# A change to a kernel

A Trainium2 kernel in Tile. Each change is traced through the code before it is run; then its result is given, and at the end why.

## The inputs

From the reference program:

~~~python
kernel_name = 'mk_conv_attn_hybrid_d2_conv_nchw128_c3f0bf'
~~~

The reference program's inputs, by name, type and shape:

~~~text
x: float32 [4, 128, 64, 64]
L0_conv_Wq: float32 [2, 4, 32, 128]
L0_conv_Wk: float32 [2, 4, 32, 128]
L0_conv_Wv: float32 [2, 4, 32, 128]
L0_conv_Wo: float32 [2, 4, 128, 32]
L0_conv_cpe_w: float32 [128, 1, 3, 3]
L0_conv_cpe_b: float32 [128]
L0_conv_ln_g: float32 [1, 128, 1, 1]
L0_conv_ln_b: float32 [1, 128, 1, 1]
L1_attn_W: float32 [384, 128]
L1_attn_b: float32 [384]
L1_ffn_W: float32 [128, 128]
L1_ffn_V: float32 [128, 128]
L1_ffn_gamma: float32 [128]
L1_ffn_beta: float32 [128]
~~~

## The kernel

This version passes the check below. Parts that the changes do not touch are left out, as marked.

~~~python
import math
from contextlib import ExitStack
import concourse.bass as bass
import concourse.tile as tile
from concourse import mybir
from concourse.masks import make_identity
from concourse._compat import with_exitstack
F32 = mybir.dt.float32
BF16 = mybir.dt.bfloat16
AF = mybir.ActivationFunctionType
ALU = mybir.AluOpType
AX = mybir.AxisListType
PSUM = bass.MemoryType.PSUM
P = 128
B, H, W = 4, 64, 64
T = H * W
WS = 16
NB = H // WS
WT = WS * WS
BR, HEADS, HD = 2, 4, 32
KR = 2
BLOCKS = ((0, 6, 0), (6, 10, 4), (10, 16, 8))
BAND = WS * W
NCH = BAND // P
BIG = 1.0e30
LAM = 0.5
SEGS = 128
SEG = T // SEGS
NH = 2 * NB
HSEGS = SEGS // NH
WARM = 11
TOL = 5e-7
TINY, HUGE = 1e-30, 1e30
QROWS = 4
NQT = WS // QROWS
QT = QROWS * WS
QKEY0 = (0, 2, 6, 8)
@with_exitstack
def conv_attn_hybrid(ctx: ExitStack, tc: tile.TileContext, ins: dict, out: bass.AP):
    nc = tc.nc
    fast = ExitStack()
    const = fast.enter_context(tc.tile_pool(name="const", bufs=1))
    dram = fast.enter_context(tc.tile_pool(name="dram", bufs=1, space=bass.MemoryType.DRAM))
    dram4 = fast.enter_context(tc.tile_pool(name="dram4", bufs=4, space=bass.MemoryType.DRAM))
    resd = [dram.tile([P, 2 * NB, BAND // 2], F32, name=f"resd{b}") for b in range(B)]
    def loaded(name, shape, dt=F32, src=None, eng=None):
        t = const.tile(shape, dt, name=name)
        (eng or nc.sync).dma_start(t, ins[name] if src is None else src)
        return t
    ident = const.tile([P, P], F32, name="ident")
    make_identity(nc, ident)
    ones = const.tile([P, P], F32, name="ones")
    nc.vector.memset(ones, 1.0)
    zeros = const.tile([P, P], BF16, name="zeros")
    nc.vector.memset(zeros, 0.0)
    causal = const.tile([P, P], F32, name="causal")
# ... lines 57 to 66 left out
    mhalf = const.tile([P, NCH], F32, name="mhalf")
    nc.vector.memset(mhalf, -0.5)
    ln_g = loaded("ln_g", [P, 1], eng=nc.scalar)
    ln_b = loaded("ln_b", [P, 1], eng=nc.scalar)
    cpe_w = loaded("cpe_w", [P, 9], eng=nc.scalar)
    cpe_b = loaded("cpe_b", [P, 1], eng=nc.scalar)
    wqT = loaded("wqT", [P, BR * P], eng=nc.scalar)
    wkT = loaded("wkT", [P, BR * P], eng=nc.scalar)
    wvT = loaded("wvT", [P, BR * P], eng=nc.scalar)
    mask_k = loaded("mask_k", [P, P], BF16, eng=nc.scalar)
    mask_q = loaded("mask_q", [P, BR * WT], BF16, eng=nc.scalar)
    pad_c = loaded("pad_c", [P, 16], eng=nc.scalar)
    woT = loaded("woT", [P, BR, P], eng=nc.scalar)
    awT = loaded("awT", [P, 3 * P], eng=nc.scalar)
    ab = loaded("ab", [P, 3], eng=nc.scalar)
    abv = loaded("abv", [P, P], src=ins["abv"].partition_broadcast(P), eng=nc.scalar)
    fwT = loaded("fwT", [P, P], eng=nc.scalar)
    fvT = loaded("fvT", [P, P], eng=nc.scalar)
    gamma = loaded("gamma", [P, 1], eng=nc.scalar)
    beta = loaded("beta", [P, 1], eng=nc.scalar)
    nc.vector.tensor_scalar(cpe_w[:, 4:5], cpe_w[:, 4:5], 1.0, None, ALU.add)
    rect = math.sqrt(1.0 + LAM * LAM * (BR - 1))
    nc.vector.tensor_scalar(woT[:, 0], woT[:, 0], 1.0 / rect, None, ALU.mult)
    nc.vector.tensor_scalar(woT[:, 1], woT[:, 1], LAM / rect, None, ALU.mult)
    ab1 = const.tile([P, 2], F32, name="ab1")
    nc.vector.tensor_scalar(ab1, ab[:, :2], 1.0, None, ALU.add)
    dmax = const.tile([P, 16], F32, name="dmax")
    nc.vector.memset(dmax, 1.0)
    dmin = const.tile([P, 16], F32, name="dmin")
    nc.vector.memset(dmin, 1.0)
    v1s = []
    for i in range(2):
        t = const.tile([P, 4, P + 1], F32, name=f"v1_{i}")
        nc.vector.memset(t, 1.0)
        v1s.append(t)
    stats = const.tile([P, B * T // 512, 6], F32, name="stats")
    wx = const.tile([P, B, NH, SEG, HSEGS], F32, name="wx")
    main = ExitStack()
    p1 = main.enter_context(tc.tile_pool(name="p1", bufs=1))
    p2 = main.enter_context(tc.tile_pool(name="p2", bufs=2))
    p3 = main.enter_context(tc.tile_pool(name="p3", bufs=3))
    px = main.enter_context(tc.tile_pool(name="px", bufs=3))
    p6 = main.enter_context(tc.tile_pool(name="p6", bufs=6))
    ps = main.enter_context(tc.tile_pool(name="ps", bufs=8, space=PSUM))
    class InOrder:
        def __init__(self, engine):
            self.engine = engine
        def __getattr__(self, name):
            op = getattr(self.engine, name)
            return lambda *a, **k: tc.keep_in_program_order(op(*a, **k))
    pe, dve, act, pool = map(InOrder, (nc.tensor, nc.vector, nc.scalar, nc.gpsimd))
    def bank():
        return ps.tile([P, 512], F32, tag="bank", name="bank")
    def run(g):
        for _ in g:
            pass
    bands = [(b, wi) for b in range(B) for wi in range(NB)]
    scale = HD ** -0.5
    def measured(pieces, eps):
        n = len(pieces)
        st = p3.tile([P, 4, 6], F32, tag="st", name="st")
        mv = p3.tile([P, 4, 2], F32, tag="mv", name="mv")
        for j, piece in enumerate(pieces):
            dve.bn_stats(st[:, j, :], piece)
        for j in range(n):
            dve.bn_aggr(mv[:, j, :], st[:, j, :])
        rs = p3.tile([P, 4], F32, tag="rs", name="rs")
        pool.tensor_scalar(rs[:, :n], mv[:, :n, 1], eps, 1.0, ALU.add, ALU.mult)
        pool.tensor_tensor(rs[:, :n], rs[:, :n], mhalf[:, :n], ALU.pow)
        return pieces, mv, rs
    def normed(found, tiles, tag):
        pieces, mv, rs = found
        xn = tiles.tile([P, 4, P], F32, tag=tag, name=tag)
        for j, piece in enumerate(pieces):
            dve.tensor_scalar(
                xn[:, j, :], piece, mv[:, j, 0:1], rs[:, j : j + 1], ALU.subtract, ALU.mult
            )
        return xn
    def turned(xn, j0, n):
        tps = bank()
        for j in range(n):
            pe.transpose(tps[:, j * P : (j + 1) * P], xn[:, j0 + j, :], ident)
        return tps
    xin = {}
    ypads = {}
    y2s = {}
    heads = {}
    def load_head(n):
        b, wi = bands[n]
        heads[n] = p1.tile([P, P], F32, tag="head", name="head")
        nc.sync.dma_start(heads[n], ins["xt"][b, wi, :, 0, :])
    def load(n):
        b, wi = bands[n]
        xin[n] = p3.tile([P, NCH, P], F32, tag="xin", name="xin")
        nc.sync.dma_start(xin[n], ins["xt"][b, wi])
    def padded(n):
        if n not in ypads:
            ypads[n] = p2.tile([P, WS + 2, W + 2], F32, tag="ypad", name="ypad")
        return ypads[n]
    def norm_rows(n):
        b, wi = bands[n]
        y = padded(n)
        below = wi < NB - 1
        first, end = (0 if wi == 0 else 1), NCH + below
        def evict(dst, src):
            act.activation(dst, src, AF.Identity, bias=ln_b, scale=ln_g)
        groups = [(0, 4), (4, 8), (8, 9)] if wi == 0 else [(1, 5), (5, end)]
        found = None
        for g in range(len(groups) + 1):
            if g:
                j0, j1 = groups[g - 1]
                xn = normed(found, p2, "xf")
            if g < len(groups):
                found = measured(
                    [xin[n][:, j, :] if j < NCH else heads.pop(n + 1) for j in range(*groups[g])],
                    1e-6,
                )
            if g:
                rows = turned(xn, 0, j1 - j0)[:, : (j1 - j0) * P]
                rows = rows.rearrange("p (r w) -> p r w", w=W)
                k1 = min(2 * j1 + 1, WS + 2)
                evict(y[:, 2 * j0 + 1 : k1, 1 : W + 1], rows[:, : k1 - 2 * j0 - 1, :])
                if j1 > NCH:
                    evict(padded(n + 1)[:, 1:3, 1 : W + 1], rows[:, 2 * (NCH - j0) :, :])
            yield
        ks = slice(1, WS + 1 + below)
        pool.tensor_copy(y[:, ks, 0:1], y[:, ks, 1:2])
        pool.tensor_copy(y[:, ks, W + 1 :], y[:, ks, W : W + 1])
        if wi == 0:
            pool.tensor_copy(y[:, 0, :], y[:, 1, :])
        if below:
            pool.tensor_copy(padded(n + 1)[:, 0, :], y[:, WS, :])
        else:
            pool.tensor_copy(y[:, WS + 1, :], y[:, WS, :])
    def taps(y2, y, c0, width):
        for tap in range(9):
            dy, dx = divmod(tap, 3)
            src = y[:, dy : dy + WS, c0 + dx : c0 + dx + width]
            if tap == 0:
                act.activation(y2, src, AF.Identity, bias=cpe_b, scale=cpe_w[:, 0:1])
            else:
                dve.scalar_tensor_tensor(
                    y2, src, cpe_w[:, tap : tap + 1], y2, ALU.mult, ALU.add
                )
            if tap % 8:
                yield
    def convolve_first():
        y = ypads.pop(0)
        for half in range(2):
            y2w = p2.tile([P, 2, WT], F32, tag="y2w", name="y2w")
            for k in range(2):
                y2 = y2w[:, k, :].rearrange("p (r c) -> p r c", c=WS)
                run(taps(y2, y, (2 * half + k) * WS, WS))
            y2s[0, half] = y2w
    def convolve(n, half):
        y = ypads[n] if half == 0 else ypads.pop(n)
        y2 = p2.tile([P, WS, 2 * WS], F32, tag="y2", name="y2")
        yield from taps(y2, y, half * 2 * WS, 2 * WS)
        y2w = p2.tile([P, 2, WT], F32, tag="y2w", name="y2w")
        act.copy(
            y2w.rearrange("p n (r c) -> p n r c", c=WS),
            y2.rearrange("p r (n c) -> p n r c", c=WS),
        )
        y2s[n, half] = y2w
    def window_inputs(w, n, wj):
        y2 = y2s[n, wj // 2][:, wj % 2, :]
        for name, wT in (("q", wqT), ("k", wkT)):
            pps = bank()
            for br in range(BR):
                pe.matmul(
                    pps[:, br * WT : (br + 1) * WT],
                    wT[:, br * P : (br + 1) * P],
                    y2,
                    start=True,
                    stop=True,
                )
            w[name] = p2.tile([P, BR * WT], F32, tag=name, name=name)
            act.copy(w[name], pps)
            yield
        vps = bank()
        v_sb = p2.tile([P, 3, BR * P], F32, tag="v_sb", name="v_sb")
        for e in range(2):
            pe.matmul(
                vps[:, e * 256 : (e + 1) * 256],
                y2[:, e * P : (e + 1) * P],
                wvT,
                start=True,
                stop=True,
            )
        act.copy(v_sb[:, 0::2, :], vps.rearrange("p (e t) -> p e t", e=2))
        nc.sync.dma_start(v_sb[:64, 1, :], v_sb[64:, 0, :])
        nc.sync.dma_start(v_sb[64:, 1, :], v_sb[:64, 2, :])
        w["v"] = v_sb
        yield
    pieces = [(br, n) for br in range(BR) for n in range(len(BLOCKS))]
    def spans(br, n):
        r0, r1, key0 = BLOCKS[n]
        return slice(br * WT + r0 * WS, br * WT + r1 * WS), br * WT + key0 * WS
    def logits(w):
        sps = [bank() for _ in range(HEADS)]
        for h in range(HEADS):
            rows = slice(h * HD, (h + 1) * HD)
            pe.matmul(sps[h], mask_k[rows], mask_q[rows], start=True, stop=False)
        for br, n in pieces:
            cols, k0 = spans(br, n)
            for h in range(HEADS):
                rows = slice(h * HD, (h + 1) * HD)
                pe.matmul(
                    sps[h][:, cols],
                    w["k"][rows, k0 : k0 + P],
                    w["q"][rows, cols],
                    start=False,
                    stop=(br, n) == pieces[-1],
                )
        for h in range(HEADS):
            es = p2.tile([P, BR * WT], F32, tag=f"es{h}", name=f"es{h}")
            act.activation(es, sps[h], AF.Exp, scale=scale)
            w["es", h] = es
    def weighted(w):
        ops, dps = bank(), bank()
        for h in range(HEADS):
            rows = slice(h * HD, (h + 1) * HD)
            pe.matmul(dps[rows], ones[:, :HD], w["es", h], start=True, stop=True)
        den = p1.tile([P, BR * WT], F32, tag="den", name="den")
        act.copy(den, dps)
        dc = p2.tile([P, 16], F32, tag="dc", name="dc")
        nc.sync.dma_start(dc, den[::HD, :])
        yield
        for br, n in pieces:
            cols, _ = spans(br, n)
            for h in range(HEADS):
                rows = slice(h * HD, (h + 1) * HD)
                c0 = br * P + h * HD
                pe.matmul(
                    ops[rows, cols],
                    w["v"][:, n, c0 : c0 + HD],
                    w["es", h][:, cols],
                    start=(br, n) == pieces[0],
                    stop=(br, n) == pieces[-1],
                )
        o_sb = p1.tile([P, BR * WT], F32, tag="o_sb", name="o_sb")
        act.copy(o_sb, ops)
        dve.tensor_tensor(dc, dc, pad_c, ALU.add)
        rc = p2.tile([P, 16], F32, tag="rc", name="rc")
        dve.reciprocal(rc, dc)
        dve.tensor_tensor(dmax, dmax, dc, ALU.max)
        dve.tensor_tensor(dmin, dmin, dc, ALU.min)
        rd = dram4.tile([HEADS, BR * WT], F32, tag="rd", name="rd")
        nc.sync.dma_start(rd.rearrange("h (a e) -> (h a) e", e=16), rc)
        rden = p1.tile([P, BR * WT], F32, tag="rden", name="rden")
        nc.sync.dma_start(rden, rd.unsqueeze(1).to_broadcast([HEADS, HD, BR * WT]))
        w["o"], w["rden"] = o_sb, rden
        yield
    oTs = {}
    def scaled(n, wj, w):
        if wj == 0:
            oTs[n] = p1.tile([P, BR, WS, W], F32, tag="oT", name="oT")
        pool.tensor_tensor(
            oTs[n][:, :, :, wj * WS : (wj + 1) * WS],
            w["o"].rearrange("p (a r c) -> p a r c", a=BR, c=WS),
            w["rden"].rearrange("p (a r c) -> p a r c", a=BR, c=WS),
            ALU.mult,
        )
    states = {}
    class Half:
        def __init__(self, n, s):
            self.n, self.s = n, s
            self.b, self.hb = bands[n][0], 2 * bands[n][1] + s
    def output0(h):
        oT = oTs[h.n].rearrange("p a r c -> p a (r c)")
        h.x = px.tile([P, 4, P], F32, tag="x1", name="x1")
        yps = bank()
        for j in range(4):
            t = slice((4 * h.s + j) * P, (4 * h.s + j + 1) * P)
            for br in range(BR):
# ... lines 342 to 347 left out
                )
        dve.tensor_tensor(
            h.x,
            yps.rearrange("p (j c) -> p j c", c=P),
# ... lines 352 to 354 left out
        if h.s == 1:
            del oTs[h.n], xin[h.n]
    def measure(h):
        h.found = measured([h.x[:, j, :] for j in range(4)], 1e-5)
    def norm(h):
        h.xn = normed(h.found, p3, "xn")
    def turn(h):
        h.xl = p2.tile([P, 512], F32, tag="xl", name="xl")
        act.copy(h.xl, turned(h.xn, 0, 4))
    def feature(h, m):
        zps = bank()
        pe.matmul(zps, awT[:, m * P : (m + 1) * P], h.xl, start=True, stop=True)
        low = p2.tile([P, 512], F32, tag="low", name="low")
        act.activation(low, zps, AF.Exp, bias=ab[:, m : m + 1])
        f = p2.tile([P, 512], F32, tag=f"f{m}", name=f"f{m}")
        dve.tensor_scalar(low, low, 1.0, None, ALU.min)
        dve.scalar_tensor_tensor(f, zps, ab1[:, m : m + 1], low, ALU.add, ALU.max)
        return f
    def queries(h):
        h.qT = feature(h, 0)
    def keys(h):
        h.kT = feature(h, 1)
    def values(h):
# ... lines 378 to 386 left out
        h.v1 = v1s[h.s]
        dve.tensor_tensor(
            h.v1[:, :, :P],
            vvps.rearrange("p (j d) -> p j d", d=P),
# ... lines 391 to 393 left out
    def turn_keys(h):
        tps = bank()
        for j in range(4):
            pe.transpose(tps[:, j * P : (j + 1) * P], h.kT[:, j * P : (j + 1) * P], ident)
        h.k1 = p2.tile([P, 512], F32, tag="k1", name="k1")
        act.copy(h.k1, tps)
    def scores(h):
        aps = bank()
        for j in range(4):
            c = slice(j * P, (j + 1) * P)
            pe.matmul(aps[:, c], h.kT[:, c], h.qT[:, c], start=True, stop=True)
        h.aT = p2.tile([P, 4, P], F32, tag="aT", name="aT")
        dve.tensor_tensor(
            h.aT,
            aps.rearrange("p (j d) -> p j d", d=P),
            causal.unsqueeze(1).to_broadcast([P, 4, P]),
            ALU.mult,
        )
    def accumulate(h):
        h.states = [states.get(h.b)]
        for e in range(2):
# ... lines 415 to 421 left out
            for d in ds:
                new = p6.tile([P, P + 1], F32, tag="state", name="state")
                if h.states[-1] is None:
                    dve.tensor_copy(new, d)
                else:
                    dve.tensor_tensor(new, h.states[-1], d, ALU.add)
                h.states.append(new)
        states[h.b] = h.states.pop()
    def attend(h, e):
        nps = bank()
# ... lines 432 to 444 left out
        rd = p3.tile([P, 2, 1], F32, tag="rd", name="rd")
        dve.tensor_scalar(rd, nv[:, :, P:], 1e-6, None, ALU.add)
        dve.reciprocal(rd, rd)
        for i in range(2):
            x = h.x[:, 2 * e + i, :]
            dve.scalar_tensor_tensor(x, nv[:, i, :P], rd[:, i, :], x, ALU.mult, ALU.add)
    def keep(h):
        rs = p1.tile([P, SEG, HSEGS], F32, tag="rs_o", name="rs_o")
        act.copy(rs, turned(h.x, 0, 4).rearrange("p (k s) -> p s k", s=SEG))
        nc.sync.dma_start(resd[h.b][:, h.hb], rs.rearrange("p s k -> p (s k)"))
    def turn_last(h):
        h.xl = p2.tile([P, 512], F32, tag="xl2", name="xl2")
        act.copy(h.xl, turned(h.xn, 0, 4))
    def product(h):
        wps = bank()
        pe.matmul(wps, fwT, h.xl, start=True, stop=True)
        act.copy(wx[:, h.b, h.hb], wps.rearrange("p (k s) -> p s k", s=SEG))
        dve.bn_stats(
            stats[:, h.b * NH + h.hb, :], wx[:, h.b, h.hb].rearrange("p s k -> p (s k)")
        )
    def layer1(n, last):
        a, c = Half(n, 0), Half(n, 1)
        y, z = last
        order = [
            (keep, z), (norm, z), None,
            (product, y), None,
            (output0, a), (measure, a), None,
            (turn_last, z), None,
            (output0, c), (norm, a), (measure, c), None,
            (turn, a), None,
            (product, z), (norm, c), None,
            (queries, a), None,
            (keys, a), None,
            (turn, c), None,
            (values, a), None,
            (queries, c), None,
            (scores, a), None,
            (keys, c), None,
            (turn_keys, a), None,
            (values, c), None,
            (accumulate, a), None,
            (turn_keys, c), None,
            (attend, a, 0), None,
            (attend, a, 1), (measure, a), None,
            (scores, c), (keep, a), (norm, a), None,
            (accumulate, c), None,
            (turn_last, a), (attend, c, 0), None,
            (attend, c, 1), (measure, c), None,
        ]
        for what in order:
            if what is None:
                yield
            elif what[1] is not None:
                what[0](*what[1:])
        halves[n] = a, c
    halves = {}
    def layer1_end(y, z):
        norm(z)
        product(y)
        yield
        keep(z)
        turn_last(z)
        yield
        product(z)
    places = [(n, wj) for n in range(len(bands)) for wj in range(NB)]
    def front(n):
        yield from norm_rows(n)
        if bands[n][1]:
            yield
        for half in range(2):
            yield from convolve(n, half)
            yield
    load(0)
    load_head(1)
    load(1)
    run(norm_rows(0))
    convolve_first()
    windows = {0: {}}
    run(window_inputs(windows[0], 0, 0))
    ahead, behind = iter(()), iter(())
    steps = {4, 7, 8, 9, *range(11, 24), 0, 1, 2}
    def between(i, gap):
        nonlocal ahead
        next(behind, None)
        if i < len(places):
            n, wj = places[i]
            if 6 * wj + gap in steps:
                next(ahead, None)
            if (wj, gap) == (0, 2):
                run(ahead)
                ahead = front(n + 1) if n + 1 < len(bands) else iter(())
    for i in range(len(places) + 2):
        if i < len(places):
            n, wj = places[i]
            if wj == 0 and n + 1 < len(bands) and bands[n + 1][1] < NB - 1:
                load_head(n + 2)
            logits(windows[i])
        if 2 <= i:
            m, wjm = places[i - 2]
            scaled(m, wjm, windows.pop(i - 2))
            if wjm == NB - 1:
                run(behind)
                behind = layer1(m, halves.pop(m - 1, (None, None)))
        between(i, 0)
        if i < len(places) and wj == 1 and n + 2 < len(bands):
            load(n + 2)
        sums = weighted(windows[i - 1]) if 1 <= i <= len(places) else iter(())
        for gap in (1, 2):
            next(sums, None)
            between(i, gap)
        run(sums)
        inputs = iter(())
        if i + 1 < len(places):
            windows[i + 1] = {}
            inputs = window_inputs(windows[i + 1], *places[i + 1])
        for gap in (3, 4, 5):
            next(inputs, None)
            between(i, gap)
        run(inputs)
    run(behind)
    run(layer1_end(*halves.pop(len(bands) - 1)))
    main.close()
    sp = fast.enter_context(tc.tile_pool(name="sp", bufs=1))
    rec = ExitStack()
    ring = rec.enter_context(tc.tile_pool(name="ring", bufs=3))
    ps_r = rec.enter_context(tc.tile_pool(name="ps_r", bufs=3, space=PSUM))
    ps_m = rec.enter_context(tc.tile_pool(name="ps_m2", bufs=2, space=PSUM))
    res = sp.tile([P, B, NH, SEG, HSEGS], F32, name="res")
# ... lines 573 to 576 left out
    mv = sp.tile([P, 2], F32, name="mv")
    nc.vector.bn_aggr(mv, stats.rearrange("p n s -> p (n s)"))
    sc = sp.tile([P, 1], F32, name="sc")
    nc.gpsimd.tensor_scalar(sc, mv[:, 1:2], 1e-5, 1.0, ALU.add, ALU.mult)
    nc.gpsimd.tensor_tensor(sc, sc, mhalf[:, :1], ALU.pow)
    nc.vector.tensor_tensor(sc, sc, gamma, ALU.mult)
    shift = sp.tile([P, 1], F32, name="shift")
    nc.vector.tensor_tensor(shift, mv[:, 0:1], sc, ALU.mult)
    nc.vector.tensor_tensor(shift, beta, shift, ALU.subtract)
    NG = 2
    GB = B // NG
    GC = GB * SEGS
    def seeded(g, s):
        bk = ps_r.tile([P, 512], F32, tag=f"bank{g}", name=f"bank{g}")
        nc.vector.tensor_scalar(
            bk[:, :GC].rearrange("p (b n k) -> p b n k", n=NH, k=HSEGS),
            wx[:, g * GB : (g + 1) * GB, :, s, :],
            sc,
            shift,
            ALU.mult,
            ALU.add,
        )
        return bk[:, :GC]
    idle = sp.tile([P, 1], F32, name="idle")
    nc.scalar.activation(idle, ones[:, :1], AF.Sigmoid)
    for g in range(NG):
        for _ in range(3):
            bk = ps_r.tile([P, 512], F32, tag=f"bank{g}", name=f"bank{g}")
# ... lines 605 to 607 left out
    warm = [sp.tile([P, GB, SEGS + 1], F32, name=f"warm{g}") for g in range(NG)]
    spare = [sp.tile([P, GB, SEGS + 1], F32, name=f"spare{g}") for g in range(NG)]
    for g in range(NG):
        nc.gpsimd.memset(warm[g][:, :, 0:1], 0.0)
    for s in range(SEG - WARM, SEG):
        for g in range(NG):
            z = seeded(g, s)
            now, was = (warm[g], spare[g]) if (SEG - 1 - s) % 2 == 0 else (spare[g], warm[g])
            if s > SEG - WARM:
                nc.tensor.matmul(
# ... lines 618 to 623 left out
    for s in range(SEG):
        ys = ring.tile([P, B * SEGS], F32, tag="ys", name="ys")
# ... lines 626 to 631 left out
        ot = ring.tile([P, B, NH, HSEGS], F32, tag="ot", name="ot")
# ... lines 633 to 636 left out
    okc = sp.tile([P, NG + 1], F32, name="okc")
    for g in range(NG):
        d = sp.tile([P, GB, SEGS], F32, tag="d", name="d", bufs=2)
# ... lines 640 to 648 left out
    okp = ps_m.tile([P, 512], F32, tag="bank", name="bank")
    nc.tensor.matmul(okp[:1, : NG + 1], ones[:, :1], okc, start=True, stop=True)
    oks = sp.tile([1, 1], F32, name="oks")
    nc.vector.tensor_reduce(oks, okp[:1, : NG + 1], AX.X, ALU.add)
    bad = sp.tile([1, 1], mybir.dt.int32, name="bad")
# ... lines 654 to 660 left out
def general(ctx: ExitStack, tc: tile.TileContext, ins: dict, out: bass.AP):
    nc = tc.nc
    const = ctx.enter_context(tc.tile_pool(name="gconst", bufs=1))
    ident = const.tile([P, P], F32, name="ident")
    make_identity(nc, ident)
    ident16 = const.tile([P, P], BF16, name="ident16")
    nc.vector.tensor_copy(ident16, ident)
    ones = const.tile([P, P], F32, name="ones")
    nc.vector.memset(ones, 1.0)
    mean_col = const.tile([P, 1], F32, name="mean_col")
    nc.vector.memset(mean_col, 1.0 / P)
    center = const.tile([P, P], F32, name="center")
    nc.vector.tensor_scalar(center, ident, -1.0 / P, None, ALU.add)
    causal = const.tile([P, P], F32, name="causal")
# ... lines 675 to 684 left out
    eps6 = const.tile([P, 1], F32, name="eps6")
    nc.vector.memset(eps6, 1e-6)
    eps5 = const.tile([P, 1], F32, name="eps5")
    nc.vector.memset(eps5, 1e-5)
    def loaded(name, shape, dt=F32, src=None, eng=None):
        t = const.tile(shape, dt, name=name)
        (eng or nc.sync).dma_start(t, ins[name] if src is None else src)
        return t
    wqT = loaded("wqT", [P, BR * P])
    wkT = loaded("wkT", [P, BR * P])
    wvT = loaded("wvT", [P, BR * P])
    ln_b = loaded("ln_b", [P, 1])
    ln_g = loaded("ln_g", [P, P], src=ins["ln_g"].rearrange("p o -> (p o)").partition_broadcast(P))
    cpe_w = loaded("cpe_w", [P, 9])
    cpe_b = loaded("cpe_b", [P, 1])
    band = const.tile([P, NQT, 4, P], BF16, name="band")
# ... lines 701 to 703 left out
    pad_top = loaded("pad_top", [P, NQT], eng=nc.scalar)
    woT = loaded("woT", [P, 2, P], src=ins["wo2T"], eng=nc.scalar)
    awT = loaded("awT", [P, 3 * P], eng=nc.scalar)
    ab = loaded("ab", [P, 3], eng=nc.scalar)
    abv = loaded("abv", [P, P], src=ins["abv"].partition_broadcast(P), eng=nc.scalar)
    fwT = loaded("fwT", [P, P], eng=nc.scalar)
    fvT = loaded("fvT", [P, P], eng=nc.scalar)
    gamma = loaded("gamma", [P, 1], eng=nc.scalar)
    beta = loaded("beta", [P, 1], eng=nc.scalar)
    nc.vector.tensor_scalar(cpe_w[:, 4:5], cpe_w[:, 4:5], 1.0, None, ALU.add)
    rect = math.sqrt(1.0 + LAM * LAM * (BR - 1))
    nc.vector.tensor_scalar(woT[0:64], woT[0:64], 1.0 / rect, None, ALU.mult)
    nc.vector.tensor_scalar(woT[64:128], woT[64:128], LAM / rect, None, ALU.mult)
    qbd = []
    for i in range(2):
        t = const.tile([P, BR, NQT, HEADS, QT], F32, name=f"qbd{i}")
        nc.gpsimd.memset(t, 0.0)
        qbd.append(t)
    res = const.tile([P, B, T], F32, name="res")
    rs3 = const.tile([P, B, T // P], F32, name="rs3")
    stats = const.tile([P, B * T // 512, 6], F32, name="stats")
    awTc = const.tile([P, 3 * P], F32, name="awTc")
    fwTc = const.tile([P, P], F32, name="fwTc")
    fwc = const.tile([P, P], F32, name="fwc")
    main = ExitStack()
    p2 = main.enter_context(tc.tile_pool(name="g_p2", bufs=2))
    p3 = main.enter_context(tc.tile_pool(name="g_p3", bufs=3))
    ps_s = main.enter_context(tc.tile_pool(name="g_ps_s", bufs=2, space=PSUM))
    ps_t = main.enter_context(tc.tile_pool(name="g_ps_t", bufs=2, space=PSUM))
    ps_m = main.enter_context(tc.tile_pool(name="g_ps_m", bufs=4, space=PSUM))
    def bank(pool=ps_m, tag="bank"):
        return pool.tile([P, 512], F32, tag=tag, name=tag)
# ... lines 736 to 743 left out
    def spread(rstd, n, rows, pool):
        diag = pool.tile([P, 512], F32, tag="diag", name="diag")
        for j in range(n):
            nc.gpsimd.tensor_scalar(
                diag[:, j * P : (j + 1) * P], ident, rstd[j], 1.0, ALU.mult, ALU.mult
            )
        bc = bank()
        nc.tensor.matmul(bc[:, : n * P], rows, diag[:, : n * P], start=True, stop=True)
        return bc
    def rstd_of(vps, rstd, n, eps):
        std = p2.tile([P, 16], F32, tag="std", name="std")
        nc.scalar.activation(std[:, :n], vps[:, :n], AF.Sqrt, bias=eps)
        nc.vector.reciprocal(rstd, std[:, :n])
    def variance(vps, at, src, n, keep=None):
        cps = bank()
        nc.tensor.matmul(cps[:, : n * P], center, src, start=True, stop=True)
        if keep is not None:
            nc.vector.tensor_copy(keep, cps[:, : n * P])
        sq = p2.tile([P, 512], F32, tag="sq", name="sq")
        nc.scalar.activation(sq[:, : n * P], cps[:, : n * P], AF.Square)
# ... lines 764 to 771 left out
    def norm_band(b, wi):
        x_t = p2.tile([P, WS + 2, W], F32, tag="x_t", name="x_t")
# ... lines 774 to 778 left out
        if hi < r1:
            nc.sync.dma_start(x_t[:, WS + 1 :, :], ins["x"][b, :, H - 1 : H, :])
        xf = x_t.rearrange("p r w -> p (r w)")
        ypad = p2.tile([P, WS + 2, W + 2], F32, tag="ypad", name="ypad")
        vps = bank()
        xc = p2.tile([P, 3, 384], F32, tag="xc", name="xc")
        for g in range(3):
            variance(vps, 3 * g, xf[:, g * 384 : (g + 1) * 384], 3, keep=xc[:, g, :])
        rstd = p2.tile([P, 16], F32, tag="rstd", name="rstd")
        rstd_of(vps, rstd[:, :9], 9, eps6)
# ... lines 789 to 803 left out
    def window_inputs(wj, ypad, qb):
        y2 = p2.tile([P, WT], F32, tag="y2", name="y2")
        y2v = y2.rearrange("p (r c) -> p r c", c=WS)
        for tap in range(9):
            dy, dx = divmod(tap, 3)
            src = ypad[:, dy : dy + WS, wj * WS + dx : wj * WS + dx + WS]
            if tap == 0:
                nc.vector.tensor_scalar(
                    y2v, src, cpe_w[:, 0:1], cpe_b, ALU.mult, ALU.add
                )
            else:
                nc.vector.scalar_tensor_tensor(
                    y2v, src, cpe_w[:, tap : tap + 1], y2v, ALU.mult, ALU.add
                )
        qps = bank()
        kps = bank()
        for br in range(BR):
            cols = slice(br * WT, (br + 1) * WT)
            nc.tensor.matmul(qps[:, cols], wqT[:, br * P : (br + 1) * P], y2, start=True, stop=True)
            nc.tensor.matmul(kps[:, cols], wkT[:, br * P : (br + 1) * P], y2, start=True, stop=True)
        for h in range(HEADS):
            rows = slice(h * HD, (h + 1) * HD)
            for br in range(BR):
                o, i = qb[rows, br, :, h, :], qps[rows, br * WT : (br + 1) * WT]
                i = i.rearrange("p (a q) -> p a q", q=QT)
                if br == 0:
                    nc.vector.tensor_copy(o, i)
                else:
                    nc.scalar.copy(o, i)
        k_sb = p2.tile([P, BR, WT], F32, tag="k_sb", name="k_sb")
        nc.scalar.copy(k_sb.rearrange("p a t -> p (a t)"), kps)
        v_sb = p2.tile([P, NQT, BR * P], F32, tag="v_sb", name="v_sb")
        for half in range(2):
            vps = bank()
            for e in range(2):
                k0 = QKEY0[2 * half + e] * WS
                nc.tensor.matmul(
                    vps[:, e * 256 : (e + 1) * 256], y2[:, k0 : k0 + P], wvT, start=True, stop=True
                )
            nc.scalar.copy(v_sb[:, 2 * half : 2 * half + 2, :].rearrange("p a t -> p (a t)"), vps)
        den = p2.tile([P, NQT, 4], F32, tag="den", name="den")
        nm = p2.tile([P, NQT, 4], F32, tag="nm", name="nm")
        return dict(qb=qb, k_sb=k_sb, v_sb=v_sb, den=den, nm=nm, attnT=[])
    def attend(w, a):
# ... lines 848 to 852 left out
        for i in range(4):
            br, pr = divmod(i, 2)
            nc.tensor.matmul(
                sps[:, i * P : (i + 1) * P],
# ... lines 857 to 862 left out
        mx = p3.tile([P, 4], F32, tag="mx", name="mx")
# ... lines 864 to 867 left out
        es = p3.tile([P, 4, P], F32, tag="es", name="es")
# ... lines 869 to 878 left out
    def turn(w, es):
        tps = bank(ps_t, "tps")
        for i in range(4):
            nc.tensor.transpose(tps[:, i * P : (i + 1) * P], es[:, i, :], ident)
        at = p3.tile([P, 4, P], F32, tag="at", name="at", bufs=5)
        nc.vector.tensor_copy(at.rearrange("p i q -> p (i q)"), tps)
        w["attnT"].append(at)
    def window_output(b, wi, wj, x_t, w):
        den, nm, v_sb, attnT = w["den"], w["nm"], w["v_sb"], w["attnT"]
        e0 = p2.tile([P, NQT, 4], F32, tag="e0", name="e0")
# ... lines 889 to 894 left out
        for half in range(2):
            aps = bank()
            for e in range(2):
                a = 2 * half + e
                for i in range(4):
                    c0 = e * 256 + i * 64
                    nc.tensor.matmul(
                        aps[:, c0 : c0 + 64],
                        attnT[a][:, i, :],
                        v_sb[:, a, i * 64 : (i + 1) * 64],
# ... lines 905 to 908 left out
            o_sb = p2.tile([P, 8, HD], F32, tag="o_sb", name="o_sb")
            for g in range(2):
                rows = slice(g * 64, (g + 1) * 64)
                r = den[rows, 2 * half : 2 * half + 2, :].rearrange("p a i -> p (a i)")
                nc.vector.tensor_tensor(
                    o_sb[rows],
# ... lines 915 to 918 left out
            for e in range(2):
                a = 2 * half + e
                nc.tensor.transpose(
                    oTps[:, a * P : (a + 1) * P],
# ... lines 923 to 925 left out
        oT = p2.tile([P, 2, NQT, QT], F32, tag="oT", name="oT")
        nc.scalar.copy(oT, oTps.rearrange("p (a g q) -> p g a q", g=2, q=QT))
        yps = bank()
        for g in range(2):
            nc.tensor.matmul(
                yps[:, :WT],
                woT[:, g, :],
                oT[:, g].rearrange("p a q -> p (a q)"),
                start=g == 0,
                stop=g == 1,
            )
        cols = slice(wj * WS, (wj + 1) * WS)
        nc.vector.tensor_tensor(
            res[:, b, wi * BAND : (wi + 1) * BAND].rearrange("p (r c) -> p r c", c=W)[:, :, cols],
            yps[:, :WT].rearrange("p (r c) -> p r c", c=WS),
            x_t[:, 1 : WS + 1, cols],
            ALU.add,
        )
    running = {}
    def linear_attention(b, wi):
# ... lines 946 to 950 left out
        rstd = p2.tile([P, 16], F32, tag="rstd", name="rstd")
        rstd_of(vps, rstd[:, :8], 8, eps5)
        yield
        for s in range(2):
            t0 = wi * BAND + s * 512
            tok = res[:, b, t0 : t0 + 512]
            bc = spread([rstd[:, 4 * s + j : 4 * s + j + 1] for j in range(4)], 4, ones, p2)
            xl = p2.tile([P, 512], F32, tag="xl", name="xl")
            nc.vector.tensor_tensor(xl, tok, bc, ALU.mult)
            qk = []
            for m in range(2):
                zps = bank()
                nc.tensor.matmul(zps, awTc[:, m * P : (m + 1) * P], xl, start=True, stop=True)
                low = p2.tile([P, 512], F32, tag="low", name="low")
                nc.vector.tensor_scalar(low, zps, ab[:, m : m + 1], 0.0, ALU.add, ALU.min)
                f = p2.tile([P, 512], F32, tag=f"f{m}", name=f"f{m}")
# ... lines 967 to 969 left out
                qk.append(f)
            yield
            qT, kT = qk
            v1 = p2.tile([P, 4, P + 1], F32, tag="v1", name="v1")
# ... lines 974 to 988 left out
            )
            yield
            ktps = bank(ps_t, "tps")
            for j in range(4):
                nc.tensor.transpose(ktps[:, j * P : (j + 1) * P], kT[:, j * P : (j + 1) * P], ident)
            k1 = p2.tile([P, 512], F32, tag="k1", name="k1")
# ... lines 995 to 999 left out
            aT = p2.tile([P, 4, P], F32, tag="aT", name="aT")
# ... lines 1001 to 1005 left out
            )
            yield
            yps = bank(ps_t, "tps")
            for j in range(4):
# ... lines 1010 to 1018 left out
                new = p2.tile([P, P + 1], F32, tag="state", name="state")
                if state is None:
                    nc.vector.tensor_copy(new, dps[:, : P + 1])
                else:
                    nc.vector.tensor_tensor(new, state, dps[:, : P + 1], ALU.add)
                state = new
                rd = p3.tile([P, 1], F32, tag="rd", name="rd")
                nc.vector.tensor_scalar(rd, nps[:, P : P + 1], 1e-6, None, ALU.add)
                nc.vector.reciprocal(rd, rd)
                yt = p2.tile([P, P], F32, tag="yt", name="yt")
                nc.vector.tensor_scalar(yt, nps[:, :P], rd, None, ALU.mult)
                nc.tensor.transpose(yps[:, c], yt, ident)
            nc.vector.tensor_tensor(tok, tok, yps, ALU.add)
            yield
        running[b] = state
        vps = bank()
# ... lines 1035 to 1037 left out
        rstd_of(vps, rs3[:, b, 8 * wi : 8 * wi + 8], 8, eps5)
        yield
        for s in range(2):
            t0 = wi * BAND + s * 512
            j0 = 8 * wi + 4 * s
            bc = spread([rs3[:, b, j0 + j : j0 + j + 1] for j in range(4)], 4, ones, p2)
            xl = p2.tile([P, 512], F32, tag="xl", name="xl")
            nc.vector.tensor_tensor(xl, res[:, b, t0 : t0 + 512], bc, ALU.mult)
            wps = bank()
            nc.tensor.matmul(wps, fwTc, xl, start=True, stop=True)
            nc.vector.bn_stats(stats[:, (b * T + t0) // 512, :], wps)
            yield
    bands = [(b, wi) for b in range(B) for wi in range(H // WS)]
    places = [(n, wj) for n in range(len(bands)) for wj in range(W // WS)]
    normed = {0: norm_band(*bands[0])}
    windows = {0: window_inputs(0, normed[0][1], qbd[0])}
    behind = iter(())
    late = None
    for g in range(NQT * len(places) + 1):
        i, a = divmod(g, NQT)
        done = late and (*late, windows[late[0]]["es"])
        if i < len(places):
            attend(windows[i], a)
            late = (i, a)
        if done:
            di, da, es = done
            turn(windows[di], es)
            if da == NQT - 1:
                n, wj = places[di]
                window_output(*bands[n], wj, normed[n][0], windows.pop(di))
                if wj == W // WS - 1:
                    for _ in behind:
                        pass
                    behind = linear_attention(*bands[n])
        if i < len(places):
            n, wj = places[i]
            if a == 1 and wj == 1 and n + 1 < len(bands):
                normed[n + 1] = norm_band(*bands[n + 1])
            if a == 1 and i + 1 < len(places):
                m, wjm = places[i + 1]
                windows[i + 1] = window_inputs(wjm, normed[m][1], qbd[(i + 1) % 2])
            next(behind, None)
    for _ in behind:
        pass
    main.close()
    sp = ctx.enter_context(tc.tile_pool(name="g_sp", bufs=2))
    ps_r = ctx.enter_context(tc.tile_pool(name="g_ps_r", bufs=2, space=PSUM))
    ps_m = ctx.enter_context(tc.tile_pool(name="ps_m2", bufs=2, space=PSUM))
    mv = sp.tile([P, 2], F32, name="mv")
    nc.vector.bn_aggr(mv, stats.rearrange("p n s -> p (n s)"))
    sc = sp.tile([P, 1], F32, name="sc")
    nc.scalar.activation(sc, mv[:, 1:2], AF.Sqrt, bias=eps5)
    nc.vector.reciprocal(sc, sc)
    nc.vector.tensor_tensor(sc, sc, gamma, ALU.mult)
    shift = const.tile([P, 1], F32, name="shift")
    nc.vector.tensor_tensor(shift, mv[:, 0:1], sc, ALU.mult)
    nc.vector.tensor_tensor(shift, beta, shift, ALU.subtract)
    nc.vector.tensor_scalar(fwc, fwc, sc, None, ALU.mult)
    wps = ps_m.tile([P, 512], F32, tag="bank", name="bank")
    nc.tensor.transpose(wps[:, :P], fwc, ident)
    fws = const.tile([P, P], F32, name="fws")
    nc.vector.tensor_copy(fws, wps[:, :P])
    NB = T // P
    def inputs_of(tb):
        diag = sp.tile([P, 512], F32, tag="diag", name="diag")
# ... lines 1103 to 1111 left out
        bc = ps_m.tile([P, 512], F32, tag="bank", name="bank")
        nc.tensor.matmul(bc, ones, diag, start=True, stop=True)
        xl = sp.tile([P, P, B], F32, tag="xl", name="xl")
# ... lines 1115 to 1121 left out
        rps = ps_r.tile([P, P, B], F32, tag="rps", name="rps")
# ... lines 1123 to 1133 left out
    for tb in range(NB):
        rps = nxt
        if tb + 1 < NB:
            nxt = inputs_of(tb + 1)
        ys = sp.tile([P, P, B], F32, tag="ys", name="ys", bufs=3)
# ... lines 1139 to 1145 left out
        ot = sp.tile([P, B, SEG, P // SEG], F32, tag="ot", name="ot")
# ... lines 1147 to 1172 left out
def _masks():
    import numpy as np
    keys = np.zeros((HEADS, HD, P), np.float32)
    for k in range(P):
        keys[:, k // WS, k] = 1.0
        keys[:, 8 + k % WS, k] = 1.0
    queries = np.zeros((HEADS, HD, BR, WT), np.float32)
    pad = np.zeros((1, BR, WT), np.float32)
    for r0, r1, key0 in BLOCKS:
        for q in range(r0 * WS, r1 * WS):
            r, c = divmod(q, WS)
            for i in range(8):
                queries[:, i, :, q] = 0.0 if abs(key0 + i - r) <= KR else -BIG
            for j in range(WS):
                queries[:, 8 + j, :, q] = 0.0 if abs(j - c) <= KR else -BIG
# ... lines 1188 to 1190 left out
    return keys.reshape(P, P), queries.reshape(P, BR * WT), np.tile(pad.reshape(HD, 16), (HEADS, 1))
def kernel(**inputs):
# ... lines 1193 to 1196 left out
    def get(name):
        return np.asarray(inputs[name])
# ... lines 1199 to 1231 left out
    for name, a in arrays.items():
        a = np.ascontiguousarray(a)
        sent[f"in_{name}"] = a
        ins[name] = nc.dram_tensor(
            f"in_{name}", a.shape, mybir.dt.from_np(a.dtype), kind="ExternalInput"
        ).ap()
    out = nc.dram_tensor("out_0", (SEG, P, B, SEGS), F32, kind="ExternalOutput").ap()
# ... lines 1239 to 1243 left out
~~~

## The check

Each version is built for the chip and then run in the instruction-level simulator with its race detector on. The run must end, and the outputs must be finite and agree with the reference within bounds. A version can fail by a data race, a semaphore race, a deadlock, NaN or inf, wrong values, a read of memory that it has not written, or a refusal by the build. The simulator fills memory that was never written with NaN and refuses most reads of bytes that still belong to an earlier tile. Tile gives a tile its slot at its first write; tiles of one tag take their slots in the order in which the code first writes them, while other ready work may be reordered; a deadlock over slots is found when the kernel is built.

## Change 1, to the kernel above

~~~diff
--- before.py
+++ after.py
@@ -124,13 +124,13 @@
     scale = HD ** -0.5
     def measured(pieces, eps):
         n = len(pieces)
-        st = p3.tile([P, 4, 6], F32, tag="st", name="st")
-        mv = p3.tile([P, 4, 2], F32, tag="mv", name="mv")
+        st = p6.tile([P, 4, 6], F32, tag="st", name="st")
+        mv = p6.tile([P, 4, 2], F32, tag="mv", name="mv")
         for j, piece in enumerate(pieces):
             dve.bn_stats(st[:, j, :], piece)
         for j in range(n):
             dve.bn_aggr(mv[:, j, :], st[:, j, :])
-        rs = p3.tile([P, 4], F32, tag="rs", name="rs")
+        rs = p6.tile([P, 4], F32, tag="rs", name="rs")
         pool.tensor_scalar(rs[:, :n], mv[:, :n, 1], eps, 1.0, ALU.add, ALU.mult)
         pool.tensor_tensor(rs[:, :n], rs[:, :n], mhalf[:, :n], ALU.pow)
         return pieces, mv, rs
@@ -173,15 +173,15 @@
         groups = [(0, 4), (4, 8), (8, 9)] if wi == 0 else [(1, 5), (5, end)]
         found = None
         for g in range(len(groups) + 1):
-            if g:
-                j0, j1 = groups[g - 1]
-                xn = normed(found, p2, "xf")
+            before = found
             if g < len(groups):
                 found = measured(
                     [xin[n][:, j, :] if j < NCH else heads.pop(n + 1) for j in range(*groups[g])],
                     1e-6,
                 )
             if g:
+                j0, j1 = groups[g - 1]
+                xn = normed(before, p2, "xf")
                 rows = turned(xn, 0, j1 - j0)[:, : (j1 - j0) * P]
                 rows = rows.rearrange("p (r w) -> p r w", w=W)
                 k1 = min(2 * j1 + 1, WS + 2)
@@ -198,30 +198,26 @@
             pool.tensor_copy(padded(n + 1)[:, 0, :], y[:, WS, :])
         else:
             pool.tensor_copy(y[:, WS + 1, :], y[:, WS, :])
-    def taps(y2, y, c0, width):
+    def taps(y2, y, c0, width, each):
         for tap in range(9):
             dy, dx = divmod(tap, 3)
             src = y[:, dy : dy + WS, c0 + dx : c0 + dx + width]
             if tap == 0:
                 act.activation(y2, src, AF.Identity, bias=cpe_b, scale=cpe_w[:, 0:1])
             else:
-                dve.scalar_tensor_tensor(
-                    y2, src, cpe_w[:, tap : tap + 1], y2, ALU.mult, ALU.add
-                )
-            if tap % 8:
+                dve.scalar_tensor_tensor(y2, src, cpe_w[:, tap : tap + 1], y2, ALU.mult, ALU.add)
+            if tap % each == 0:
                 yield
-    def convolve_first():
-        y = ypads.pop(0)
-        for half in range(2):
-            y2w = p2.tile([P, 2, WT], F32, tag="y2w", name="y2w")
-            for k in range(2):
-                y2 = y2w[:, k, :].rearrange("p (r c) -> p r c", c=WS)
-                run(taps(y2, y, (2 * half + k) * WS, WS))
-            y2s[0, half] = y2w
+    def convolve_first(wj):
+        half, k = divmod(wj, 2)
+        if k == 0:
+            y2s[0, half] = p2.tile([P, 2, WT], F32, tag="y2w", name="y2w")
+        y2 = y2s[0, half][:, k, :].rearrange("p (r c) -> p r c", c=WS)
+        run(taps(y2, ypads[0], wj * WS, WS, 8))
     def convolve(n, half):
         y = ypads[n] if half == 0 else ypads.pop(n)
         y2 = p2.tile([P, WS, 2 * WS], F32, tag="y2", name="y2")
-        yield from taps(y2, y, half * 2 * WS, 2 * WS)
+        yield from taps(y2, y, half * 2 * WS, 2 * WS, 1 + half)
         y2w = p2.tile([P, 2, WT], F32, tag="y2w", name="y2w")
         act.copy(
             y2w.rearrange("p n (r c) -> p n r c", c=WS),
@@ -306,6 +302,7 @@
                 )
         o_sb = p1.tile([P, BR * WT], F32, tag="o_sb", name="o_sb")
         act.copy(o_sb, ops)
+        yield
         dve.tensor_tensor(dc, dc, pad_c, ALU.add)
         rc = p2.tile([P, 16], F32, tag="rc", name="rc")
         dve.reciprocal(rc, dc)
@@ -466,8 +463,8 @@
         a, c = Half(n, 0), Half(n, 1)
         y, z = last
         order = [
-            (keep, z), (norm, z), None,
-            (product, y), None,
+            (keep, z), None,
+            (norm, z), (product, y), None,
             (output0, a), (measure, a), None,
             (turn_last, z), None,
             (output0, c), (norm, a), (measure, c), None,
@@ -486,10 +483,10 @@
             (turn_keys, c), None,
             (attend, a, 0), None,
             (attend, a, 1), (measure, a), None,
-            (scores, c), (keep, a), (norm, a), None,
-            (accumulate, c), None,
-            (turn_last, a), (attend, c, 0), None,
-            (attend, c, 1), (measure, c), None,
+            (scores, c), (keep, a), None,
+            (accumulate, c), (norm, a), None,
+            (attend, c, 0), None,
+            (turn_last, a), (attend, c, 1), (measure, c), None,
         ]
         for what in order:
             if what is None:
@@ -507,32 +504,26 @@
         yield
         product(z)
     places = [(n, wj) for n in range(len(bands)) for wj in range(NB)]
-    def front(n):
-        yield from norm_rows(n)
-        if bands[n][1]:
-            yield
-        for half in range(2):
-            yield from convolve(n, half)
-            yield
+    def front():
+        for n in range(1, len(bands)):
+            yield from norm_rows(n)
+            if bands[n][1]:
+                yield
+            for half in range(2):
+                yield from convolve(n, half)
+                yield
     load(0)
     load_head(1)
     load(1)
     run(norm_rows(0))
-    convolve_first()
+    convolve_first(0)
     windows = {0: {}}
     run(window_inputs(windows[0], 0, 0))
-    ahead, behind = iter(()), iter(())
-    steps = {4, 7, 8, 9, *range(11, 24), 0, 1, 2}
+    ahead, behind = front(), iter(())
     def between(i, gap):
-        nonlocal ahead
+        if i < len(places) and (i % NB or gap in (0, 5)) and (i or gap):
+            next(ahead, None)
         next(behind, None)
-        if i < len(places):
-            n, wj = places[i]
-            if 6 * wj + gap in steps:
-                next(ahead, None)
-            if (wj, gap) == (0, 2):
-                run(ahead)
-                ahead = front(n + 1) if n + 1 < len(bands) else iter(())
     for i in range(len(places) + 2):
         if i < len(places):
             n, wj = places[i]
@@ -541,11 +532,12 @@
             logits(windows[i])
         if 2 <= i:
             m, wjm = places[i - 2]
-            scaled(m, wjm, windows.pop(i - 2))
             if wjm == NB - 1:
                 run(behind)
                 behind = layer1(m, halves.pop(m - 1, (None, None)))
         between(i, 0)
+        if 2 <= i:
+            scaled(m, wjm, windows.pop(i - 2))
         if i < len(places) and wj == 1 and n + 2 < len(bands):
             load(n + 2)
         sums = weighted(windows[i - 1]) if 1 <= i <= len(places) else iter(())
@@ -553,6 +545,8 @@
             next(sums, None)
             between(i, gap)
         run(sums)
+        if i < NB - 1:
+            convolve_first(i + 1)
         inputs = iter(())
         if i + 1 < len(places):
             windows[i + 1] = {}
~~~

### Trace

1. Hunks in order, no judgement.
 - `measured`: `st`, `mv`, `rs` move from `p3` (3 slots) to `p6` (6 slots).
 - `norm_rows`: `measured` of group g now precedes `normed` of group g-1, through `before`; touches `xf`, `st`, `mv`, `rs`.
 - `taps`: yields when `tap % each == 0`.
 - `convolve_first(wj)`: one window per call, reads `ypads[0]` without a pop; writes `y2w`.
 - `convolve`: passes `1 + half`.
 - `weighted`: one more `yield` after `act.copy(o_sb, ops)`.
 - `layer1` order: `norm(z)`, `norm(a)`, `turn_last(a)` move later.
 - `front` becomes a single generator over all bands; `between` steps it on new terms.
 - `scaled` moves behind `between(i, 0)`; `convolve_first(i + 1)` is called for i = 0, 1, 2 after `run(sums)`.

2. `measured`. Per partition the three tiles hold 96 + 32 + 16 = 144 bytes; three more slots add 432 bytes before padding. The total is not formed here. All operands stay in SBUF, so `pool.tensor_scalar` and the `pow` on GpSimd keep away from PSUM. In `norm_rows` two statistics are live at once, and six slots hold them. Closed.

3. `norm_rows`, is `before` ever None when used? For wi = 1 the groups are (1,5),(5,9). At g = 0 `before` = None and is unused. At g = 1 `before` is group 0's result, and `found` becomes group 1's. At g = 2 nothing is measured, `before` is group 1's. The popped head tile stays referenced in the pieces and is normalised at g = 2. For wi = 0 the three groups work alike. Right values.

4. Step count of `front`. Band 1: `norm_rows` yields 3 times, plus one since wi = 1, giving 4. Half 0: each = 1, taps 0..8 yield 9 times, the copy follows, then one yield: 10. Half 1: each = 2, taps 0,2,4,6,8 yield 5 times, plus one: 6. Total 20. A wi = 0 band yields 4 in `norm_rows` and none extra: also 20.

5. Step supply from `between`. At i = 0 only gap 5 passes both conditions (gap 0 fails `(i or gap)`). At i = 1, 2, 3 all six gaps pass: 19 steps by the end of i = 3. At i = 4 gaps 0 and 5 pass. A middle trip: i = 4n to 4n+3 supplies 2 + 18 = 20.

6. Is `y2s` present when `window_inputs` looks it up? `y2s[1, 0]` is set in segment 14: 1 + 6 + 6 = 13 after i = 2, so i = 3 gap 0. `window_inputs` for place 4 starts at i = 3 after gap 2. `y2s[1, 1]` is set in segment 20, at i = 4 gap 0, and is needed at i = 5. The last band, 15, gets segment 20 at i = 60 gap 0, below 64. Lookups hold. For band 0, `convolve_first(1)` runs at i = 0 before `window_inputs` for (0,1), and (2), (3) likewise at i = 1, 2. No missing key.

7. Slots of `ypad`. The tag is in `p2`, so 2 slots. `run(norm_rows(0))` writes ypads[0] and, through `evict(padded(n + 1)[:, 1:3, ...])`, ypads[1]. Both slots are then taken. When is ypads[2] first written? In `norm_rows(1)` at g = 2, j0, j1 = 5, 9, `j1 > NCH` holds (9 > 8), so `evict(padded(2)[:, 1:3, 1 : W + 1], ...)` runs in segment 3. Segments: 1 at i = 0 gap 5, 2 at i = 1 gap 0, 3 at i = 1 gap 1.

8. Who still reads ypads[0] at that point? `convolve_first(1)` was written at i = 0. `convolve_first(2)` comes at i = 1 after gap 2, and `convolve_first(3)` at i = 2 after gap 2. Both follow segment 3 in the code. Each starts with `act.activation(y2, src, ...)` whose `src` is in ypads[0]. So the third tile of a two-slot tag is first written while the first tile has readers that come later.

9. Could the scheduler lift those readers ahead of the write? Both the evict and tap 0 go through `act`, which is `InOrder` and wraps each op in `tc.keep_in_program_order`. The evict into ypads[2] is an `act.activation` in that order before tap 0 of `convolve_first(2)`. The evict needs a slot. ypads[0] frees its slot only after all its accessors, taps of windows 2 and 3 included. Those taps begin with an ScalarE op behind the evict.

10. Could the other slot serve? ypads[1] is read by `convolve(1, 0)` and `convolve(1, 1)`, segments 5 to 19, all later than segment 3, and their tap 0 is also on `act`. So neither slot can come free. In the code before the change, `convolve_first()` ran whole, with `ypads.pop(0)`, ahead of every `between`, so the readers of ypads[0] preceded the evict. The move removes exactly that.

11. Steady state for contrast: ypads[n+2] is first written in band n+1's segment 3 at i = 4n+1 gap 1, while the last reader of ypads[n] is its segment 19 at i = 4n-1 gap 5. That is fine; only band 0 is late.

12. Remaining places. `y2w`: (1,0) takes a slot at i = 3 gap 0, after the last read of (0,0) at i = 0. `weighted`: three pieces now; gaps 1 and 2 take two, `run(sums)` the third, and `w["o"]`, `w["rden"]` exist before `scaled` an iteration later. `scaled` of i-2 still comes before `weighted` of i-1, so single-slot `o_sb` and `rden` are read first.

13. `scaled` against `layer1`: for wjm = 3, `between(i, 0)` runs only `keep(z)`; `output0(a)` is the third part at gap 2, after `scaled`. In `layer1`, `turn_last(a)` follows `norm(a)`, and `product(y)` still reads the `xl2` made in the earlier layer. `output0` lines are partly left out, but its place in the order did not change.

14. Weighing. Data reach the right names everywhere. The one fault is the slot cycle: evict into ypads[2] waits for ypads[0], whose readers sit behind the evict in ScalarE's fixed order. It is independent of timing and appears when slots are assigned in the build, before any value is computed. The forecast is a deadlock over the `ypad` slots.

Verdict before the run: it deadlocks (chance of passing: 4 in 100).

### Result

The version deadlocked.

~~~text
DeadlockException: Deadlock detected!
Tile xin_907 (needed by I-908, InstDMACopy from kernel.py::161) is waiting for a slot of tag 'xin' (without tag= or offset=, a tile's tag is its name) of pool 'p3' (bufs=3); all of that tag's slots are held by xin_149, xin_153, xin_394.
Tile head_2130 (needed by I-2131, InstDMACopy from kernel.py::157) is waiting for a slot of tag 'head' (without tag= or offset=, a tile's tag is its name) of pool 'p1' (bufs=1); all of that tag's slots are held by head_722.
Tile ypad_417 (needed by I-418, InstActivation from kernel.py::116) is waiting for a slot of tag 'ypad' (without tag= or offset=, a tile's tag is its name) of pool 'p2' (bufs=2); all of that tag's slots are held by ypad_155, ypad_216.
If the tiles on a line above must be live at the same time, raise bufs= for their tag or give some of them another tag.
  line 1233, in kernel: with tile.TileContext(nc) as tc:
~~~

## Trying a fix

Steps 7 to 10 found it: the message's `ypad_417` is the third `ypad` tile, ypads[2], and I-418 its evict; `ypad_155` and `ypad_216` are ypads[0] and ypads[1]. The waits of `xin_907` and `head_2130` follow from it. All band-0 taps must precede segment 3.

~~~diff
--- before.py
+++ after.py
@@ -546,6 +546,6 @@
             between(i, gap)
         run(sums)
-        if i < NB - 1:
-            convolve_first(i + 1)
+        if i == 0:
+            convolve_first(1)
         inputs = iter(())
         if i + 1 < len(places):
@@ -554,4 +554,6 @@
         for gap in (3, 4, 5):
             next(inputs, None)
+            if i == 0 and gap < 5:
+                convolve_first(gap - 1)
             between(i, gap)
         run(inputs)
~~~

Windows 1, 2 and 3 are convolved at i = 0, so every reader of ypads[0] precedes the evict at i = 1 gap 1. The step supply stays at 19 and 20. `y2w` still has two tiles live, and its third comes at i = 3 gap 0. No `ypad` slot is added, which spares SBUF. Left-out lines, the 432 extra bytes of `p6` and a hidden second fault remain risks. Chance of passing: 87 in 100.

The patched version passed the check.

The pass confirms that the reordering cures the fault for the check; the patched version was not run on a chip. It does not test the two edits apart. "All band-0 taps must precede segment 3" is too strong: a third `ypad` slot could also break the cycle, if SBUF has room for it. The patch gives up spreading windows 2 and 3 of band 0 over i = 1 and i = 2; the rest of the change stays.

## Why change 1 failed

The rule that decides the case is printed with the check: a tile gets its slot at its first write. A write that waits for a slot therefore cannot stand ahead, in one engine's kept order, of the reads that must free that slot. Before the change `convolve_first()` ran whole ahead of the loop, so every read of band 0's pad came before any step that started a third one.

On a chip. The build stops while the instructions are being ordered, so no program exists and nothing reaches a chip.

The trace in hindsight. The forecast was right. Steps 7 to 10 decided it.

Step 11 is false as a general statement: "ypads[n+2] is first written in band n+1's segment 3 at i = 4n+1 gap 1". Where band n+1 is the last of its image, `below` is false and no evict reaches the next pad. For n = 2, ypads[4] is first written in band 4's second step, at i = 13 gap 0, not at i = 9 gap 1. Where band n+1 is the first of its image it has three groups, so the evict into the next pad stands in its fourth step: for n = 3, ypads[5] is first written at i = 13 gap 2, not at gap 1. Its finding, that only band 0 is late, stands, and the pass of the patched version agrees with it.

Step 13 says that `between(i, 0)` "runs only `keep(z)`". While i is below `len(places)` and `front` has steps left, the same call also advances `front` by one step. That does not touch `oTs`, so its conclusion about `scaled` is not harmed.

The counts of 20 steps per band and 19 by the end of i = 3 recount correctly. Step 13 leaned on `output0`, partly left out. The waits on `xin` and `head` were not foreseen; neither remained once the `ypad` order was mended.

To carry over. When a producer generator is advanced alongside consumers that were moved later, list for each tag the first write that reuses a slot and the last read of the tile holding it, start-up trips included. If, for every slot of the tag, a use that must free it has to wait behind that write, through one engine kept in program order or through a chain of dependencies, the slots form a cycle; one slot that can come free without the write is enough to avoid it.
